# Attention phase: the diagonal of the query-key pair matrix computed by a split elementwise product and ones matmuls, at a new place in each step

A Trainium2 kernel in raw Bass, reviewed for correctness before it was run.

## The reference

~~~python
import numpy as np
import jax
import jax.numpy as jnp
def _softmax(x, axis=-1):
    return jax.nn.softmax(x, axis=axis)
def _gelu(x):
    return jax.nn.gelu(x, approximate=True)
def _silu(x):
    return jax.nn.silu(x)
def _sigmoid(x):
    return jax.nn.sigmoid(x)
def _layernorm(x, axis=-1, eps=1e-05):
    m = jnp.mean(x, axis=axis, keepdims=True)
    v = jnp.var(x, axis=axis, keepdims=True)
    return (x - m) / jnp.sqrt(v + eps)
def _scatter_add(tgt, idx, src, axis=0):
    return tgt.at[idx].add(src)
def _segment_sum(src, seg, n):
    return jax.ops.segment_sum(src, seg, n)
kernel_name = 'mk_seq_preln_d1_jaxref_r4_15a2a5'
def setup_inputs(seed: int=0):
    np.random.seed(seed)
    _w = jnp.asarray
    def _L0_attn_setup():
        import jax, jax.numpy as jnp
        import numpy as np
        H, DK, DV, GG = (16, 128, 128, 16)
        NG = DK // GG
        SCALE = DK ** (-0.5)
        EPS = 1e-05
        def _short_conv(x, w):
            K = w.shape[1]
            xp = jnp.pad(x, ((0, 0), (K - 1, 0), (0, 0)))
            y = jax.lax.conv_general_dilated(xp, jnp.transpose(w)[:, None, :], (1,), 'VALID', dimension_numbers=('NWC', 'WIO', 'NWC'), feature_group_count=w.shape[0])
            return jax.nn.silu(y)
        def _l2norm(x, eps=1e-06):
            return x * jax.lax.rsqrt(jnp.sum(x * x, -1, keepdims=True) + eps)
        def _forward(hidden_states, Wq, Wk, Wv, conv_q, conv_k, conv_v, Wf1, Wf2, Wb, A_log, dt_bias, Wg, bg, norm_w, Wo):
            B, T, D = hidden_states.shape
            q = _short_conv(hidden_states @ Wq, conv_q).reshape(B, T, H, DK)
            k = _short_conv(hidden_states @ Wk, conv_k).reshape(B, T, H, DK)
            v = _short_conv(hidden_states @ Wv, conv_v).reshape(B, T, H, DV)
            q = _l2norm(q) * SCALE
            k = _l2norm(k)
            g_grouped = (hidden_states @ Wf1 @ Wf2).reshape(B, T, H, NG)
            g_eff = -jnp.exp(A_log)[:, None] * jax.nn.softplus(g_grouped + dt_bias.reshape(H, NG))
            g_eff = jnp.repeat(g_eff, GG, axis=-1)
            beta = jax.nn.sigmoid(hidden_states @ Wb)
            def step(S, inp):
                qt, kt, vt, gt, bt = inp
                S = S * jnp.exp(gt)[..., None]
                err = jnp.einsum('bhk,bhkv->bhv', kt, S)
                delta = bt[..., None] * (vt - err)
                S = S + kt[..., None] * delta[:, :, None, :]
                ot = jnp.einsum('bhk,bhkv->bhv', qt, S)
                return (S, ot)
            tm = lambda x: jnp.moveaxis(x, 1, 0)
            S0 = jnp.zeros((B, H, DK, DV), hidden_states.dtype)
            _, o = jax.lax.scan(step, S0, (tm(q), tm(k), tm(v), tm(g_eff), tm(beta)))
            o = jnp.moveaxis(o, 0, 1)
            gate = (hidden_states @ Wg + bg).reshape(B, T, H, DV)
            y = o * jax.nn.silu(gate)
            y = y * jax.lax.rsqrt(jnp.mean(y * y, -1, keepdims=True) + EPS) * norm_w
            return y.reshape(B, T, H * DV) @ Wo
        key = jax.random.key(seed)
        ks = jax.random.split(key, 16)
        B, T, D = (2, 256, 512)
        KD, VD = (H * DK, H * DV)
        init = lambda k, sh: jax.random.normal(k, sh, jnp.float32) * 0.02
        return {'hidden_states': jax.random.normal(ks[0], (B, T, D), jnp.float32), 'Wq': init(ks[1], (D, KD)), 'Wk': init(ks[2], (D, KD)), 'Wv': init(ks[3], (D, VD)), 'conv_q': init(ks[4], (KD, 4)), 'conv_k': init(ks[5], (KD, 4)), 'conv_v': init(ks[6], (VD, 4)), 'Wf1': init(ks[7], (D, DV)), 'Wf2': init(ks[8], (DV, H * NG)), 'Wb': init(ks[9], (D, H)), 'A_log': jnp.log(jax.random.uniform(ks[10], (H,), jnp.float32, 1.0, 16.0)), 'dt_bias': jnp.zeros((H * NG,), jnp.float32), 'Wg': init(ks[11], (D, VD)), 'bg': jnp.zeros((VD,), jnp.float32), 'norm_w': jnp.ones((DV,), jnp.float32), 'Wo': init(ks[12], (VD, D))}
    _L0_attn_in = _L0_attn_setup()
    def _L0_ffn_setup():
        import jax, jax.numpy as jnp
        import numpy as np
        D_MODEL = 512
        D_FF = 352
        N_EXPERTS = 6
        TOP_K = 2
        B, S = (8, 1024)
        key = jax.random.key(seed)
        ks = jax.random.split(key, 6)
        x = jax.random.normal(ks[0], (B, S, D_MODEL), dtype=jnp.float32)
        W1 = jax.random.normal(ks[1], (N_EXPERTS, D_MODEL, D_FF), dtype=jnp.float32) * 0.02
        b1 = jax.random.normal(ks[2], (N_EXPERTS, D_FF), dtype=jnp.float32) * 0.02
        W2 = jax.random.normal(ks[3], (N_EXPERTS, D_FF, D_MODEL), dtype=jnp.float32) * 0.02
        b2 = jax.random.normal(ks[4], (N_EXPERTS, D_MODEL), dtype=jnp.float32) * 0.02
        gate_W = jax.random.normal(ks[5], (N_EXPERTS, D_MODEL), dtype=jnp.float32) * 0.02
        return {'x': x, 'gate_W': gate_W, 'W1': W1, 'b1': b1, 'W2': W2, 'b2': b2}
    _L0_ffn_in = _L0_ffn_setup()
    _d = {'L0_attn_hidden_states': _L0_attn_in['hidden_states'], 'L0_attn_Wq': _L0_attn_in['Wq'], 'L0_attn_Wk': _L0_attn_in['Wk'], 'L0_attn_Wv': _L0_attn_in['Wv'], 'L0_attn_conv_q': _L0_attn_in['conv_q'], 'L0_attn_conv_k': _L0_attn_in['conv_k'], 'L0_attn_conv_v': _L0_attn_in['conv_v'], 'L0_attn_Wf1': _L0_attn_in['Wf1'], 'L0_attn_Wf2': _L0_attn_in['Wf2'], 'L0_attn_Wb': _L0_attn_in['Wb'], 'L0_attn_A_log': _L0_attn_in['A_log'], 'L0_attn_dt_bias': _L0_attn_in['dt_bias'], 'L0_attn_Wg': _L0_attn_in['Wg'], 'L0_attn_bg': _L0_attn_in['bg'], 'L0_attn_norm_w': _L0_attn_in['norm_w'], 'L0_attn_Wo': _L0_attn_in['Wo'], 'L0_ffn_gate_W': _L0_ffn_in['gate_W'], 'L0_ffn_W1': _L0_ffn_in['W1'], 'L0_ffn_b1': _L0_ffn_in['b1'], 'L0_ffn_W2': _L0_ffn_in['W2'], 'L0_ffn_b2': _L0_ffn_in['b2']}
    _x0 = _d['L0_attn_hidden_states']
    _d['L0_attn_hidden_states'] = jax.random.normal(jax.random.fold_in(jax.random.key(seed), 1), (4, 1024, 512), dtype=_x0.dtype)
    del _x0
    return _d
def reference(L0_attn_hidden_states, L0_attn_Wq, L0_attn_Wk, L0_attn_Wv, L0_attn_conv_q, L0_attn_conv_k, L0_attn_conv_v, L0_attn_Wf1, L0_attn_Wf2, L0_attn_Wb, L0_attn_A_log, L0_attn_dt_bias, L0_attn_Wg, L0_attn_bg, L0_attn_norm_w, L0_attn_Wo, L0_ffn_gate_W, L0_ffn_W1, L0_ffn_b1, L0_ffn_W2, L0_ffn_b2):
    def _L0_attn_ref(hidden_states, Wq, Wk, Wv, conv_q, conv_k, conv_v, Wf1, Wf2, Wb, A_log, dt_bias, Wg, bg, norm_w, Wo):
        import jax, jax.numpy as jnp
        import numpy as np
        H, DK, DV, GG = (16, 128, 128, 16)
        NG = DK // GG
        SCALE = DK ** (-0.5)
        EPS = 1e-05
        def _short_conv(x, w):
            K = w.shape[1]
            xp = jnp.pad(x, ((0, 0), (K - 1, 0), (0, 0)))
            y = jax.lax.conv_general_dilated(xp, jnp.transpose(w)[:, None, :], (1,), 'VALID', dimension_numbers=('NWC', 'WIO', 'NWC'), feature_group_count=w.shape[0])
            return jax.nn.silu(y)
        def _l2norm(x, eps=1e-06):
            return x * jax.lax.rsqrt(jnp.sum(x * x, -1, keepdims=True) + eps)
        def _forward(hidden_states, Wq, Wk, Wv, conv_q, conv_k, conv_v, Wf1, Wf2, Wb, A_log, dt_bias, Wg, bg, norm_w, Wo):
            B, T, D = hidden_states.shape
            q = _short_conv(hidden_states @ Wq, conv_q).reshape(B, T, H, DK)
            k = _short_conv(hidden_states @ Wk, conv_k).reshape(B, T, H, DK)
            v = _short_conv(hidden_states @ Wv, conv_v).reshape(B, T, H, DV)
            q = _l2norm(q) * SCALE
            k = _l2norm(k)
            g_grouped = (hidden_states @ Wf1 @ Wf2).reshape(B, T, H, NG)
            g_eff = -jnp.exp(A_log)[:, None] * jax.nn.softplus(g_grouped + dt_bias.reshape(H, NG))
            g_eff = jnp.repeat(g_eff, GG, axis=-1)
            beta = jax.nn.sigmoid(hidden_states @ Wb)
            def step(S, inp):
                qt, kt, vt, gt, bt = inp
                S = S * jnp.exp(gt)[..., None]
                err = jnp.einsum('bhk,bhkv->bhv', kt, S)
                delta = bt[..., None] * (vt - err)
                S = S + kt[..., None] * delta[:, :, None, :]
                ot = jnp.einsum('bhk,bhkv->bhv', qt, S)
                return (S, ot)
            tm = lambda x: jnp.moveaxis(x, 1, 0)
            S0 = jnp.zeros((B, H, DK, DV), hidden_states.dtype)
            _, o = jax.lax.scan(step, S0, (tm(q), tm(k), tm(v), tm(g_eff), tm(beta)))
            o = jnp.moveaxis(o, 0, 1)
            gate = (hidden_states @ Wg + bg).reshape(B, T, H, DV)
            y = o * jax.nn.silu(gate)
            y = y * jax.lax.rsqrt(jnp.mean(y * y, -1, keepdims=True) + EPS) * norm_w
            return y.reshape(B, T, H * DV) @ Wo
        return _forward(hidden_states, Wq, Wk, Wv, conv_q, conv_k, conv_v, Wf1, Wf2, Wb, A_log, dt_bias, Wg, bg, norm_w, Wo)
    def _L0_ffn_ref(x, gate_W, W1, b1, W2, b2):
        import jax, jax.numpy as jnp
        import numpy as np
        D_MODEL = 512
        D_FF = 352
        N_EXPERTS = 6
        TOP_K = 2
        B, S = (8, 1024)
        gate_logits = jnp.einsum('bd,ed->be', x.mean(axis=1), gate_W)
        gate_probs = jax.nn.softmax(gate_logits, axis=-1)
        topk_vals, topk_idx = jax.lax.top_k(gate_probs, TOP_K)
        topk_vals = topk_vals / topk_vals.sum(axis=-1, keepdims=True)
        W1g = W1[topk_idx]
        b1g = b1[topk_idx]
        W2g = W2[topk_idx]
        b2g = b2[topk_idx]
        h = jnp.einsum('bsd,bkdf->bksf', x, W1g) + b1g[:, :, None, :]
        h = jax.nn.gelu(h, approximate=False)
        eo = jnp.einsum('bksf,bkfd->bksd', h, W2g) + b2g[:, :, None, :]
        return jnp.einsum('bk,bksd->bsd', topk_vals, eo)
    x = L0_attn_hidden_states
    x = x + _L0_attn_ref(_layernorm(x, axis=-1), L0_attn_Wq, L0_attn_Wk, L0_attn_Wv, L0_attn_conv_q, L0_attn_conv_k, L0_attn_conv_v, L0_attn_Wf1, L0_attn_Wf2, L0_attn_Wb, L0_attn_A_log, L0_attn_dt_bias, L0_attn_Wg, L0_attn_bg, L0_attn_norm_w, L0_attn_Wo)
    x = x + _L0_ffn_ref(_layernorm(x, axis=-1), L0_ffn_gate_W, L0_ffn_W1, L0_ffn_b1, L0_ffn_W2, L0_ffn_b2)
    return x
_drawn_inputs = setup_inputs
def setup_inputs(seed=0):
    import zlib
    import numpy as np
    out = dict(_drawn_inputs(seed))
    spreads = {'L0_attn_dt_bias': (0.0, 0.8), 'L0_attn_bg': (0.0, 0.8), 'L0_attn_norm_w': (1.0, 0.6)}
    factors = {'L0_attn_Wq': 8.0,
     'L0_attn_Wk': 8.0,
     'L0_attn_Wv': 8.0,
     'L0_attn_conv_q': 8.0,
     'L0_attn_conv_k': 8.0,
     'L0_attn_conv_v': 8.0,
     'L0_attn_Wf1': 8.0,
     'L0_attn_Wf2': 8.0,
     'L0_attn_Wb': 8.0,
     'L0_attn_A_log': 8.0,
     'L0_attn_Wg': 8.0,
     'L0_attn_Wo': 8.0,
     'L0_ffn_b1': 64.0,
     'L0_ffn_b2': 28.308,
     'L0_ffn_gate_W': 4.872,
     'L0_ffn_W1': 6.223,
     'L0_ffn_W2': 5.695}
    for name, (base, spread) in spreads.items():
        noise = np.random.default_rng([zlib.crc32(name.encode()), seed]).standard_normal(out[name].shape)
        drawn = base * np.exp(spread * noise) if base else spread * noise
        out[name] = jnp.asarray(drawn.astype(out[name].dtype))
    for name, factor in factors.items():
        out[name] = (out[name] * factor).astype(out[name].dtype)
    return out
~~~

## The kernel before

This version passed the check below.

Parts that the change does not touch are left out, as marked.

~~~python
from contextlib import ExitStack
import concourse.bass as bass
from concourse import mybir
P = 128
F32 = mybir.dt.float32
F32R = mybir.dt.float32r
I32 = mybir.dt.int32
U32 = mybir.dt.uint32
ALU = mybir.AluOpType
ACT = mybir.ActivationFunctionType
AX_X = mybir.AxisListType.X
class Step:
    def __init__(self, odd, z=None, par_z=None, z_first=False, a=None, par_a=None, m=None, par_m=None, jm=None,
                 m_first=False, b=None, par_b=None, jb=None, c=None, ends=False, e=None, he=None, je=None):
        self.odd = odd
        self.z, self.par_z, self.z_first = z, par_z, z_first
        self.a, self.par_a = a, par_a
        self.m, self.par_m, self.jm, self.m_first = m, par_m, jm, m_first
        self.b, self.par_b, self.jb = b, par_b, jb
        self.c, self.ends = c, ends
        self.e, self.he, self.je = e, he, je
class Signal:
    def __init__(self, sem, per):
        self.sem, self.per = sem, per
    def at(self, unit, k):
        return unit * self.per + k
def wait_apart(eng, sem, value, passed):
    eng.wait_ge(sem, value)
    eng.sem_inc(passed, 1)
def preln_delta_moe(nc, x, Wq, Wk, Wv, conv_q, conv_k, conv_v, Wf1, Wf2, Wb, A_log, dt_bias, Wg, bg,
                    norm_w, Wo, gate_W, W1, b1, W2, b2, out):
    B, T, D = x.shape
    H = A_log.shape[0]
    HC = Wq.shape[1]
    NG = Wf2.shape[1] // H
    GG = P // NG
    KC = D // P
    J = T // P
    UC = B * P
    TAPS = conv_q.shape[1]
    HALO = TAPS - 1
    LEVELS = 7
    SCALE = float(P) ** -0.5
    L2_EPS, LN_EPS = 1e-6, 1e-5
    E, _, FF = W1.shape
    FCH = [(0, 128), (128, 128), (256, FF - 256)]
    NF = len(FCH)
    assert HC == H * P and UC == 512 and H * NG == P and H % 2 == 0 and J % 2 == 0 and J > 2 and 256 < FF <= 384
    GRAIN = 2.0 ** 46
    assert 1 << LEVELS == P
    PRODUCTS = [(2 * UC - (2 * UC >> l), UC >> l) for l in range(LEVELS + 1)]
    PC = PRODUCTS[-1][0] + PRODUCTS[-1][1]
    y_scratch = nc.dram_tensor("y_scratch", [J, B, P, H, P], F32, kind="Internal").ap()
    beta_scratch = nc.dram_tensor("beta_scratch", [H, J, UC], F32, kind="Internal").ap()
    decay_scratch = nc.dram_tensor("decay_scratch", [H, NG, J, PC], F32, kind="Internal").ap()
    with ExitStack() as whole:
        bank = [whole.enter_context(nc.psum_tensor(f"bank{i}", [P, 512], F32)) for i in range(8)]
        ident = whole.enter_context(nc.sbuf_tensor("ident", [P, P], F32))
        ones = whole.enter_context(nc.sbuf_tensor("ones", [P, P], F32))
        ln_eps = whole.enter_context(nc.sbuf_tensor("ln_eps", [P, 1], F32))
# ... lines 61 to 64 left out
def attention(nc, ctx, env):
# ... lines 66 to 73 left out
    def sb(name, shape, dt=F32):
        return ctx.enter_context(nc.sbuf_tensor(name, shape, dt))
    def sem(name):
        return ctx.enter_context(nc.semaphore(name))
# ... lines 78 to 88 left out
    ZI = sb("ZI", [P, LEVELS - 1, UC], F32R)
# ... lines 90 to 94 left out
    HEAD_LOADS = 8
    head_loaded = sem("head_loaded")
    def load_head(sp, h, par):
# ... lines 98 to 101 left out
        for m, c in enumerate((conv_q, conv_k, conv_v)):
            sp.dma_start(taps[par][:, m, :], c[at, :]).then_inc(head_loaded, 16)
        sp.dma_start(bg_col[par][:], bg.rearrange("(c o) -> c o", o=1)[at, :]).then_inc(head_loaded, 16)
    with ExitStack() as c0:
        def sb0(name, shape, dt=F32):
            return c0.enter_context(nc.sbuf_tensor(name, shape, dt))
        def sem0(name):
            return c0.enter_context(nc.semaphore(name))
# ... lines 110 to 154 left out
        NCONST = 5 + NG
        ATANH = [2.0 / n for n in range(1, 16, 2)]
        SP_STEPS = 4 + len(ATANH)
# ... lines 158 to 189 left out
        @block.gpsimd
        def _(pool):
            nc.gpsimd.memset(ident[:], 0.0).then_inc(pool_steps, 1)
            pool.wait_ge(pool_steps, 1)
            nc.gpsimd.affine_select(out=ident[:], in_=ident[:], compare_op=ALU.not_equal, fill=1.0, base=0,
                                    pattern=[[-1, P]], channel_multiplier=1).then_inc(pool_steps, 1)
# ... lines 196 to 198 left out
            nc.gpsimd.memset(l2_eps[:], L2_EPS)
            nc.gpsimd.memset(level_mask[:], GRAIN).then_inc(pool_steps, 1)
            nc.gpsimd.memset(all_pairs[:, 1], 0.0)
            nc.gpsimd.memset(state[:], 0.0)
            pool.wait_ge(pool_steps, 3)
            nc.gpsimd.tensor_copy(ident_r[:], ident[:])
            nc.gpsimd.tensor_copy(ones_r[:], ones[:])
# ... lines 206 to 212 left out
            for l in range(LEVELS):
                half, blocks = 1 << l, P >> (l + 1)
                m = level_mask[:, l, :].rearrange("p (b m s) -> p b m s", b=B, m=blocks)
                nc.gpsimd.affine_select(out=m, in_=m, compare_op=ALU.is_ge, fill=0.0, base=0,
                                        pattern=[[0, B], [-2 * half, blocks], [0, half]],
                                        channel_multiplier=1).then_inc(pool_steps, 1)
                pool.wait_ge(pool_steps, 4 + 2 * l)
                nc.gpsimd.affine_select(out=m, in_=m, compare_op=ALU.is_ge, fill=0.0, base=half - 1,
                                        pattern=[[0, B], [2 * half, blocks], [0, half]],
                                        channel_multiplier=-1).then_inc(pool_steps, 1)
            with pool.Fori(0, J) as j:
                pool.wait_ge(decay_ready, j + 1)
                for l in range(LEVELS):
                    if l > 0:
                        pool.wait_ge(products_ready, j * LEVELS + l)
                    (at, n), (to, _) = PRODUCTS[l:l + 2]
                    pair = decay[:, at:at + n].rearrange("p (m two) -> p m two", two=2)
# ... lines 230 to 282 left out
        def _(act):
# ... lines 284 to 293 left out
            def chunk(j, first):
                for k in range(KC):
                    act.wait_ge(x_transposed, j * KC + (k + 1))
                    nc.scalar.activation(xT[:, k, bass.ds(j * UC, UC)], bank[k][:], ACT.Copy).then_inc(xT_ready, 1)
                act.wait_ge(beta_logits_done, j + 1)
                if not first:
                    act.wait_ge(beta_steps, j * 2 - 1)
                nc.scalar.activation(b_exp[:], bank[5][0:H, :], ACT.Exp, scale=-1.0).then_inc(beta_exp_ready, 1)
                act.wait_ge(f1_done, j + 1)
                nc.scalar.activation(f1_sb[:], bank[4][:], ACT.Copy).then_inc(f1_ready, 1)
                if not first:
                    decays(j - 1)
# ... lines 306 to 325 left out
        def _(pe):
            pe.wait_ge(pool_steps, 2)
            pe.wait_ge(consts_loaded, 16 * NCONST)
            with pe.Fori(0, J // 2) as jj:
                for p in range(2):
# ... lines 331 to 346 left out
                    pe.wait_ge(f1_ready, j + 1)
                    nc.tensor.matmul(bank[6][:], wf2[:], f1_sb[:], start=True, stop=True).then_inc(f2_done, 1)
    pre = sb("pre", [P, 3, B, HALO + P])
    conv = sb("conv", [P, 3, B, P])
    silu = sb("silu", [P, 2, UC])
    v_u = sb("v_u", [P, UC])
    gate = sb("gate", [P, UC])
    squares = sb("squares", [P, 2, UC], F32R)
    squares_rest = sb("squares_rest", [P, 2, UC], F32R)
    rnorm = sb("rnorm", [P, 2, UC])
    decay_u = [sb(f"decay_u{p}", [P, PC]) for p in range(2)]
    beta_u = sb("beta_u", [P, UC])
    q_hat, k_hat = silu[:, 0], silu[:, 1]
    KQ = sb("KQ", [P, 2, UC])
    KQ_scan = sb("KQ_scan", [P, 2, UC])
    KR = sb("KR", [P, UC])
    X = [sb(f"X{p}", [P, UC], F32R) for p in range(2)]
# ... lines 364 to 372 left out
    y_sq = sb("y_sq", [P, UC])
    y_rn = sb("y_rn", [P, UC])
    y_out = y_rn
    REFINEMENTS = 2
    dve_waits_passed, pool_waits_passed = sem("dve_waits_passed"), sem("pool_waits_passed")
    unit_loaded = signal("unit_loaded", 32)
    y_stored = sem("y_stored")
    qk_projected = signal("qk_projected", 2)
    v_projected = signal("v_projected", 1)
    gate_projected = signal("gate_projected", 1)
    sums_done = signal("sums_done", 2)
    diag_done = signal("diag_done", 1)
    level_done = signal("level_done", LEVELS)
    z_done = signal("z_done", LEVELS - 1)
    x_done = signal("x_done", LEVELS - 1)
    t_done = signal("t_done", LEVELS - 1)
    k_transposed = signal("k_transposed", 1)
    u_done = signal("u_done", 1)
    product_done = signal("product_done", REFINEMENTS)
    correction_done = signal("correction_done", REFINEMENTS)
    o_state_done = signal("o_state_done", 1)
    delta_done = signal("delta_done", 1)
    o_done = signal("o_done", 1)
    s_done = signal("s_done", 1)
    y_sums_done = signal("y_sums_done", 1)
# ... lines 398 to 404 left out
    hats_ready = signal("hats_ready", 1)
    unit_ready = signal("unit_ready", 1)
    scaled = signal("scaled", LEVELS)
    pairs_ready = signal("pairs_ready", LEVELS + 1)
    t1_ready = signal("t1_ready", 1)
    x1_ready = signal("x1_ready", 1)
# ... lines 411 to 414 left out
    scan_ready = signal("scan_ready", 1)
    pairs_kept = signal("pairs_kept", 1)
    silu_ready = signal("silu_ready", 2)
    squares_ready = signal("squares_ready", 2)
# ... lines 419 to 434 left out
    def wait(eng, sig, unit, k):
        eng.wait_ge(sig.sem, sig.at(unit, k))
    def cols(b):
        return slice(b * P, (b + 1) * P)
    def half_cols(b):
# ... lines 440 to 470 left out
    def _(sp):
# ... lines 472 to 483 left out
        for u in range(1, H * J):
            h, j = u // J, u % J
            if j == 2 and 1 <= h < H - 1:
                load_next(h, h % 2)
            wait(sp, unit_ready, u - 1, 1)
            if u >= 2:
                wait(sp, keys_scaled, u - 2, LEVELS)
# ... lines 491 to 493 left out
    def _(pe):
        def step(s):
            z, a, m, b, c = s.z, s.a, s.m, s.b, s.c
            def project(w, ks):
# ... lines 498 to 501 left out
                if ks[0] == 0:
                    if w == 0 and s.z_first:
                        pe.wait_ge(head_loaded, z * (16 * HEAD_LOADS // J) + 16 * HEAD_LOADS)
                    if w == 0:
                        if m is not None:
                            wait(pe, v_pre_ready, m, 1)
                        elif a is not None:
                            wait(pe, qk_pre_ready, a, 1)
                    elif w == 1:
                        if b is not None:
                            wait(pe, gate_ready, b, 1)
                        elif a is not None:
                            wait(pe, qk_pre_ready, a, 2)
                    elif w == 2:
                        if a is not None:
                            wait(pe, qk_pre_ready, a, 1)
                        else:
                            wait(pe, v_pre_ready, b, 1)
                    elif a is not None:
                        wait(pe, qk_pre_ready, a, 2)
                    else:
                        wait(pe, gate_ready, c, 1)
                for k in ks:
                    last = nc.tensor.matmul(bank[w % 2][:], weights[par][:, w, k, :],
                                            xT[:, k, u % J * UC:(u % J + 1) * UC], start=k == 0, stop=k == KC - 1)
                if ks[-1] == KC - 1:
                    last.then_inc(done.sem, 1)
            def diagonal():
                if m is None:
                    return
                wait(pe, unit_ready, m, 1)
                if b is not None:
                    wait(pe, k_rows_ready, b, 1)
                for i in range(B):
                    last = nc.tensor.matmul(bank[4][:, cols(i)], KR[:, cols(i)], q_hat[:, cols(i)], start=True, stop=True)
                last.then_inc(diag_done.sem, 1)
            def level(l):
                if m is None:
                    return
                if l == 0:
                    wait(pe, unit_ready, m, 1)
                else:
                    wait(pe, scaled, m, l)
                    wait(pe, keys_scaled, m, l)
                    wait(pe, pairs_ready, m, l)
                to = bank[3 + l % 2][:].rearrange("p (k b m s) -> p k b m s", k=2, b=B, s=1 << l)
                for i in range(B):
                    last = nc.tensor.matmul(to[:, :, i], KR[:, cols(i)], halves(KQ[:, :, cols(i)], l, 1),
                                            start=True, stop=True)
                last.then_inc(level_done.sem, 1)
            def transpose_pairs():
                if m is None:
                    return
                wait(pe, pairs_ready, m, 2)
                if b is not None:
                    wait(pe, x_ready, b, LEVELS - 1)
                for i in range(B):
                    last = nc.tensor.matmul(bank[5][:, cols(i)], pairs[:, 0, cols(i)], ident_r[:], start=True, stop=True)
                last.then_inc(t_done.sem, 1)
            def inverse_z(l):
# ... lines 562 to 567 left out
                for i in range(B):
                    last = nc.tensor.matmul(bank[5][:, half_cols(i)], pairs[:, l, cols(i)], halves(T_inv[:, cols(i)], l, 0),
                                            start=True, stop=True)
                last.then_inc(z_done.sem, 1)
            def inverse_xt(l):
# ... lines 573 to 577 left out
                else:
                    wait(pe, x1_ready, b, 1)
                    if a is not None:
                        wait(pe, sums_taken, a - 1, 2)
                    if c is not None and c >= 1:
                        pe.wait_ge(y_sums_free, c)
                if l < LEVELS - 1:
# ... lines 585 to 592 left out
            def sums(which):
# ... lines 594 to 603 left out
                nc.tensor.matmul(bank[2][:], ones_r[:], squares_rest[:, which, :], start=False,
                                 stop=True).then_inc(sums_done.sem, 1)
            def apply_inverse(u, to):
                for i in range(B):
# ... lines 608 to 638 left out
            def refine(u, n):
                if u is None:
                    return
                if n == 0:
                    wait(pe, pairs_kept, u, 1)
                    wait(pe, delta_ready, u, 1)
                else:
# ... lines 646 to 655 left out
            def output():
# ... lines 657 to 659 left out
                for i in range(B):
                    last = nc.tensor.matmul(bank[6][:, cols(i)], delta[:, cols(i)], pairs_scan[c % 2][:, 1, cols(i)],
                                            start=False, stop=i == B - 1, skip_group_check=True)
                last.then_inc(o_done.sem, 1)
            def next_state():
                if c is None:
                    return
                for i in range(B):
                    last = nc.tensor.matmul(bank[7][:, cols(i)], k_rows[c % 2][:, cols(i)], delta[:, cols(i)], start=True,
                                            stop=True)
                last.then_inc(s_done.sem, 1)
            def transpose_keys():
                if m is None:
                    return
                wait(pe, keys_scaled, m, LEVELS)
                wait(pe, pairs_ready, m, LEVELS)
                for i in range(B):
                    last = nc.tensor.transpose(bank[4][:, cols(i)], KR[:, cols(i)], ident[:])
                last.then_inc(k_transposed.sem, 1)
            def y_sums():
                if c is None:
                    return
                if a is not None:
                    wait(pe, sums_taken, a, 2)
                wait(pe, y_sq_ready, c, 1)
                nc.tensor.matmul(bank[2][:], mean_ones[:], y_sq[:], start=True, stop=True).then_inc(y_sums_done.sem, 1)
            correct_by_residual(0)
            project(2, (0, 1))
            inverse_z(1)
            project(2, (2,))
            diagonal()
            level(0)
            inverse_xt(1)
            refine(c, 1)
            project(2, (3,))
            inverse_z(2)
            level(1)
            project(3, (0,))
            inverse_xt(2)
            correct_by_residual(1)
            project(3, (1,))
            inverse_z(3)
            project(3, (2,))
            level(2)
            inverse_xt(3)
            output()
            project(3, (3,))
# ... lines 707 to 736 left out
    def _(dve):
        dve.sem_inc(state_ready.sem, 1)
        def step(s):
# ... lines 740 to 761 left out
            def scale(l):
# ... lines 763 to 765 left out
                if l == 0:
                    wait(dve, unit_ready, m, 1)
                else:
                    wait(dve, scaled, m, l)
                blocks = UC >> (l + 1)
                pair = products(1 - s.odd, l).rearrange("p (m two) -> p m two", two=2)
                second_halves = halves(KQ[:], l, 1)
                nc.vector.tensor_tensor(second_halves, second_halves,
                                        pair[:, :, 0:1].unsqueeze(1).to_broadcast([P, 2, blocks, 1 << l]),
                                        ALU.mult).then_inc(scaled.sem, 1)
            def keep_diagonal():
                if m is None:
                    return
                wait_apart(dve, diag_done.sem, diag_done.at(m, 1), dve_waits_passed)
                if b is not None:
                    wait_apart(dve, pairs_kept.sem, pairs_kept.at(b, 1), dve_waits_passed)
                nc.vector.copy_predicated(by_batch(all_pairs[:, 1]), on_each_batch(ident[:].bitcast(I32)),
                                          by_batch(bank[4][:])).then_inc(pairs_ready.sem, 1)
            def keep_pairs(l):
                if m is None:
                    return
                src = bank[3 + l % 2][:].rearrange("p (k m s) -> p k m s", k=2, s=1 << l)
                mask = level_mask[:, l].rearrange("p (m s) -> p m s", s=1 << l)
                wait_apart(dve, pairs_ready.sem, pairs_ready.at(m, l + 1), dve_waits_passed)
                nc.vector.copy_predicated(halves(all_pairs[:], l, 1),
                                          mask.bitcast(I32).unsqueeze(1).to_broadcast([P, 2, UC >> (l + 1), 1 << l]), src)
                if b is not None:
                    if l == 0:
                        wait(dve, x1_ready, b, 1)
                        wait(dve, t_done, b, 1)
                    else:
                        wait(dve, z_done, b, l)
                nc.vector.scalar_tensor_tensor(halves(pairs[:, l], l, 1), src[:, 0], 1.0 / GRAIN, mask, ALU.mult,
                                               ALU.mult).then_inc(pairs_ready.sem, 1)
            def first_inverse():
                if m is None:
# ... lines 802 to 831 left out
            def next_state():
# ... lines 833 to 837 left out
                else:
                    wait(dve, chunk_decay_ready, c, 1)
                    for i in range(B):
                        last = nc.vector.scalar_tensor_tensor(state[:, cols(i)], state[:, cols(i)], chunk_decay[c % 2][:, i:i + 1],
                                                              bank[7][:, cols(i)], ALU.mult, ALU.add)
                    last.then_inc(state_ready.sem, 1)
            def keep_chunk_decay():
# ... lines 845 to 853 left out
            def hats():
                if a is None:
                    return
                wait(dve, rnorm_ready, a, 2)
                nc.vector.tensor_tensor(k_hat, silu[:, 1], rnorm[:, 1], ALU.mult)
                nc.vector.scalar_tensor_tensor(q_hat, silu[:, 0], SCALE, rnorm[:, 0], ALU.mult,
                                               ALU.mult).then_inc(hats_ready.sem, 1)
            def unit_inputs():
# ... lines 862 to 864 left out
                wait(dve, hats_ready, a, 1)
                if m is not None:
                    wait(dve, k_transposed, m, 1)
                nc.vector.tensor_tensor(KR[:], k_hat, beta_u[:], ALU.mult)
                if m is not None:
                    wait(dve, scan_ready, m, 1)
                decay = products(s.odd, 0)
                nc.vector.scalar_tensor_tensor(KQ[:, 0], k_hat, -1.0, decay, ALU.mult, ALU.mult)
                nc.vector.tensor_tensor(KQ[:, 1], q_hat, decay, ALU.mult).then_inc(unit_ready.sem, 1)
            halo(m, s.m_first, b, v_conv_steps, TAPS - 1, slice(2, 3), v_halo_ready)
            correct_delta(0)
            add_identity_to_z(1)
            keep_diagonal()
            scale(0)
            keep_pairs(0)
            normalised_output()
            take_residual(c, 1)
            add_identity_to_z(2)
            convolve(0, (1,))
            scale(1)
            keep_pairs(1)
            convolve(0, (2,))
            correct_delta(1)
            add_identity_to_z(3)
            scale(2)
            keep_pairs(2)
            convolve(0, (3,))
            convolve(1, (1,))
            gated_output()
            add_identity_to_z(4)
# ... lines 895 to 916 left out
    def _(act):
        def step(s):
            z, a, m, b, c, e = s.z, s.a, s.m, s.b, s.c, s.e
            def take_projection(w):
# ... lines 921 to 928 left out
                nc.scalar.activation(pre[:, w, :, HALO:HALO + P], by_batch(bank[w % 2][:]),
                                     ACT.Copy).then_inc(ready.sem, 1)
            def first_tap(w):
                u, before, par = (z, a, s.par_z) if w < 2 else (m, b, s.par_m)
# ... lines 933 to 938 left out
                if before is not None:
                    if w < 2:
                        wait(act, squares_rest_ready, before, w + 1)
                    else:
                        wait(act, v_silu_ready, before, 1)
                nc.scalar.activation(conv[:, w], pre[:, w, :, 0:P], ACT.Copy,
                                     scale=taps[par][:, w, 0:1]).then_inc(tapped.sem, 1)
            def silu_squares(w):
                if a is None:
                    return
                wait(act, qk_conv_steps, a, (w + 1) * (TAPS - 1))
                if w == 0 and m is not None:
                    wait(act, diag_done, m, 1)
                    wait(act, unit_ready, m, 1)
                nc.scalar.activation(silu[:, w], conv[:, w].rearrange("p b t -> p (b t)"),
                                     ACT.Silu).then_inc(silu_ready.sem, 1)
                wait(act, silu_ready, a, w + 1)
                nc.scalar.activation(squares[:, w], silu[:, w], ACT.Square).then_inc(squares_ready.sem, 1)
            def silu_v():
                if b is None:
                    return
                wait(act, v_conv_steps, b, TAPS - 1)
                nc.scalar.activation(v_u[:], conv[:, 2].rearrange("p b t -> p (b t)"),
                                     ACT.Silu).then_inc(v_silu_ready.sem, 1)
            def silu_gate():
                if b is None:
                    return
                wait(act, gate_projected, b, 1)
                nc.scalar.activation(gate[:], bank[1][:], ACT.Silu, bias=bg_col[s.par_b][:, 0:1]).then_inc(gate_ready.sem, 1)
            def inverse_norm(w):
                if a is None:
                    return
                wait(act, sums_done, a, w + 1)
                if w == 0 and m is not None:
                    wait(act, unit_ready, m, 1)
                nc.scalar.activation(rnorm[:, w], bank[2][:], ACT.Ln, bias=l2_eps[:, 0:1]).then_inc(sums_taken.sem, 1)
                wait(act, sums_taken, a, w + 1)
                nc.scalar.activation(rnorm[:, w], rnorm[:, w], ACT.Exp, scale=-0.5).then_inc(rnorm_ready.sem, 1)
            def take_t(l):
                if b is None:
                    return
                wait(act, t_done, b, l + 1)
                nc.scalar.activation(halves(T_inv[:], l, 0), bank[5][:, 0:UC // 2].rearrange("p (m s) -> p m s", s=1 << l),
                                     ACT.Copy).then_inc(t_ready.sem, 1)
            def take_x(l):
                if b is None:
                    return
                wait(act, x_done, b, l)
                nc.scalar.activation(halves(X[b % 2][:], l, 1), bank[2][:, 0:UC // 2].rearrange("p (m s) -> p m s", s=1 << l),
                                     ACT.Copy).then_inc(x_ready.sem, 1)
            def take_right_side():
                if b is None:
                    return
                wait(act, u_done, b, 1)
                nc.scalar.activation(U_r[:], bank[7][:], ACT.Copy).then_inc(u_ready.sem, 1)
                nc.scalar.activation(U_sb[:], bank[7][:], ACT.Copy).then_inc(u_kept.sem, 1)
            def take_delta():
                if b is None:
                    return
                wait(act, delta_done, b, 1)
                nc.scalar.activation(delta[:], bank[7][:], ACT.Copy).then_inc(delta_ready.sem, 1)
            def square_output():
                if c is None:
# ... lines 1002 to 1004 left out
            def keep_scaled():
# ... lines 1006 to 1008 left out
                if b is not None:
                    wait(act, o_state_done, b, 1)
                nc.scalar.activation(KQ_scan[:], KQ[:], ACT.Copy).then_inc(scan_ready.sem, 1)
            def keep_rows():
                if m is None:
                    return
                wait(act, k_transposed, m, 1)
                nc.scalar.activation(k_rows[m % 2][:], bank[4][:], ACT.Copy).then_inc(k_rows_ready.sem, 1)
            def keep_all_pairs():
                if m is None:
                    return
                wait(act, pairs_ready, m, LEVELS + 1)
                nc.scalar.activation(pairs_scan[m % 2][:], all_pairs[:], ACT.Copy).then_inc(pairs_kept.sem, 1)
            def inverse_rms():
                if c is None:
                    return
                if c >= 1:
                    act.wait_ge(y_stored, 16 * c)
                wait(act, y_sums_done, c, 1)
                nc.scalar.activation(y_rn[:], bank[2][:], ACT.Ln, bias=ln_eps[:, 0:1]).then_inc(y_sums_free, 1)
                act.wait_ge(y_sums_free, c + 1)
                nc.scalar.activation(y_rn[:], y_rn[:], ACT.Exp, scale=-0.5).then_inc(y_rn_ready.sem, 1)
            def store_output():
                if e is None:
                    return
                wait(act, y_ready, e, 1)
                act.dma_start(y_scratch[s.je, :, :, s.he, :].rearrange("b v t -> v b t"),
                              by_batch(y_out[:])).then_inc(y_stored, 16)
            silu_v()
            take_t(1)
            take_x(1)
            store_output()
            take_projection(2)
            first_tap(2)
            take_t(2)
            take_x(2)
            take_t(3)
            take_x(3)
            silu_squares(0)
            square_output()
            silu_gate()
            take_t(4)
# ... lines 1051 to 1069 left out
        act.wait_ge(y_stored, 16 * H * J)
    @block.gpsimd
    def _(pool):
        def scale_keys(u, odd, l):
            if l == 0:
                wait_apart(pool, unit_ready.sem, unit_ready.at(u, 1), pool_waits_passed)
            else:
                wait_apart(pool, scaled.sem, scaled.at(u, l), pool_waits_passed)
                wait_apart(pool, keys_scaled.sem, keys_scaled.at(u, l), pool_waits_passed)
            wait_apart(pool, level_done.sem, level_done.at(u, l + 1), pool_waits_passed)
            first_halves = halves(KR[:], l, 0)
            second = products(odd, l).rearrange("p (m two) -> p m two", two=2)[:, :, 1:2]
            nc.gpsimd.tensor_tensor(first_halves, first_halves, second.to_broadcast([P, UC >> (l + 1), 1 << l]),
                                    ALU.mult).then_inc(keys_scaled.sem, 1)
        def squares_left(u, w):
            if u is None:
                return
            wait_apart(pool, silu_ready.sem, silu_ready.at(u, w + 1), pool_waits_passed)
            nc.gpsimd.tensor_tensor(conv[:, w].rearrange("p b t -> p (b t)"), silu[:, w], silu[:, w],
                                    ALU.mult).then_inc(square_ready.sem, 1)
            wait_apart(pool, square_ready.sem, square_ready.at(u, w + 1), pool_waits_passed)
            wait_apart(pool, squares_ready.sem, squares_ready.at(u, w + 1), pool_waits_passed)
            nc.gpsimd.tensor_tensor(squares_rest[:, w], conv[:, w].rearrange("p b t -> p (b t)"), squares[:, w],
                                    ALU.subtract).then_inc(squares_rest_ready.sem, 1)
        def first_x(u, before):
            wait_apart(pool, pairs_ready.sem, pairs_ready.at(u, 2), pool_waits_passed)
            if before is not None:
                wait_apart(pool, correction_done.sem, correction_done.at(before, REFINEMENTS), pool_waits_passed)
            nc.gpsimd.tensor_tensor(X[u % 2][:], pairs[:, 0], ident_each[:], ALU.add).then_inc(x1_ready.sem, 1)
        def step(s):
            if s.m is None:
                squares_left(s.a, 0)
                squares_left(s.a, 1)
                return
            for l in range(LEVELS):
                if l >= LEVELS - 2:
                    squares_left(s.a, l - (LEVELS - 2))
                scale_keys(s.m, 1 - s.odd, l)
                if l == 1:
                    first_x(s.m, s.c)
        walk(pool, step)
def mixture(nc, ctx, env):
    (x, Wo, gate_W, W1, b1, W2, b2, out, y_scratch, bank, ident, ones, ln_eps) = (env[n] for n in (
        "x", "Wo", "gate_W", "W1", "b1", "W2", "b2", "out", "y_scratch", "bank", "ident", "ones", "ln_eps"))
    (B, T, D, H, KC, J, E, FF, FCH, NF, LN_EPS) = (env[n] for n in (
        "B", "T", "D", "H", "KC", "J", "E", "FF", "FCH", "NF", "LN_EPS"))
    TOP = 2
    HALVES = T // 512
    GROUPS = HALVES * TOP * NF
    LAST = FCH[-1][1]
    BIAS_ROW = LAST
    assert LAST < P and LAST % 32 == 0
    QUARTERS = 4
    HQ = H // QUARTERS
    SUM_AT, LOGITS_AT, EXPS_AT, SPREAD_AT = 0, min(1, J - 2), min(2, J - 2), J - 2
    def sb(name, shape, dt=F32):
        return ctx.enter_context(nc.sbuf_tensor(name, shape, dt))
    def sem(name):
        return ctx.enter_context(nc.semaphore(name))
# ... lines 1129 to 1186 left out
    EXPERT_LOADS = 16 * TOP * 3
    FIRST_LOADS = 16 * 3
    ROUTE_STEPS = 7
    block = ctx.enter_context(nc.Block())
    @block.sync
    def _(sp):
# ... lines 1193 to 1198 left out
        def load_experts(b):
# ... lines 1200 to 1204 left out
            for n, e in enumerate(chosen):
                at = bass.ds(e, 1)
                sp.dma_start(w1[:, n], W1[at].rearrange("a (k p) f -> p (a k) f", p=P)).then_inc(first_loaded[n], 16)
                sp.dma_start(b1_col[:, n, 0:2], b1[at, 0:256].rearrange("a (c p) -> p (a c)", p=P),
                             allow_slow_non_contiguous=True).then_inc(first_loaded[n], 16)
                sp.dma_start(b1_col[0:LAST, n, 2:3], b1[at, 256:FF].rearrange("a p -> p a"),
                             allow_slow_non_contiguous=True).then_inc(first_loaded[n], 16)
            for n, e in enumerate(chosen):
                at = bass.ds(e, 1)
                sp.dma_start(w2[:, n, 0:2], W2[at, 0:256, :].rearrange("a (c p) d -> p (a c) d", p=P)).then_inc(experts_loaded, 16)
                sp.dma_start(w2[0:LAST, n, 2], W2[at, 256:FF, :].rearrange("a p d -> (a p) d")).then_inc(experts_loaded, 16)
                sp.dma_start(w2[BIAS_ROW:BIAS_ROW + 1, n, 2], b2[at, :]).then_inc(experts_loaded, 16)
        load_tile(0, 0)
        wo_rows = Wo.rearrange("(h v) d -> v h d", v=P)
# ... lines 1219 to 1221 left out
        for k in range(KC):
            sp.dma_start(gate_w[:, k, :], gate_W.rearrange("e (k p) -> p k e", p=P)[:, k, :],
                         allow_slow_non_contiguous=True).then_inc(gate_loaded, 16)
        for j in range(2, J):
            load_tile(0, j)
# ... lines 1227 to 1233 left out
    def _(pe):
# ... lines 1235 to 1261 left out
        def spread_share(b):
            pe.wait_ge(share_ready, b + 1)
            nc.tensor.matmul(bank[7][:, 0:TOP], ones[0:1, :], share[:], start=True, stop=True).then_inc(share_spread, 1)
        def widen(b, t, n, c):
            g = (t * TOP + n) * NF + c
# ... lines 1267 to 1316 left out
    def _(dve):
        def take_tile(b, j):
# ... lines 1319 to 1328 left out
            if n >= 2:
                dve.wait_ge(xn_transposed, n - 1)
            nc.vector.tensor_scalar(xn[p][:], x1[b % 2][:, j], mv[:, 0:1], rstd[:], ALU.subtract, ALU.mult).then_inc(xn_ready, 1)
        def sum_tokens(b):
            dve.wait_ge(xnT_ready, b * J + J)
# ... lines 1334 to 1397 left out
    def _(act):
# ... lines 1399 to 1404 left out
        def take_transposed(b, j):
            act.wait_ge(xn_transposed, b * J + j + 1)
            nc.scalar.activation(xnT[b % 2][:, :, j * P:(j + 1) * P], bank[2 + j % 2][:].rearrange("p (k t) -> p k t", k=KC),
                                 ACT.Copy).then_inc(xnT_ready, 1)
        def exponents(b):
            act.wait_ge(route_steps, b * ROUTE_STEPS + 3)
# ... lines 1411 to 1447 left out
_INS = ["hidden_states", "Wq", "Wk", "Wv", "conv_q", "conv_k", "conv_v", "Wf1", "Wf2", "Wb", "A_log", "dt_bias", "Wg",
        "bg", "norm_w", "Wo"]
_INS = ["L0_attn_" + n for n in _INS] + ["L0_ffn_" + n for n in ("gate_W", "W1", "b1", "W2", "b2")]
def kernel(**inputs):
# ... lines 1452 to 1457 left out
    for name in _INS:
        a = _np.ascontiguousarray(inputs[name])
        arrays[f"in_{name}"] = a
        args.append(nc.dram_tensor(f"in_{name}", a.shape, _mybir.dt.from_np(a.dtype), kind="ExternalInput").ap())
    shape = inputs["L0_attn_hidden_states"].shape
    args.append(nc.dram_tensor("out_0", shape, _mybir.dt.from_np(_np.dtype("float32")), kind="ExternalOutput").ap())
# ... lines 1464 to 1467 left out
~~~

## The change

The diagonal of the query-key pair matrix only needs one dot product per token, so four full fp32 matmuls per unit are wasteful. GpSimd now forms `KR * q_hat` elementwise, ScalarE rounds it to float32r, and GpSimd takes the remainder. Two float32r matmuls against `ones_r` then sum over the partitions into `bank[4]`. The stage borrows `rnorm[:, 1]`, `squares[:, 1]` and `squares_rest[:, 1]` while they are idle, and it moves later in the step so that `level(0)` no longer waits behind it.

~~~diff
--- before.py
+++ after.py
@@ -381,8 +381,11 @@
     v_projected = signal("v_projected", 1)
     gate_projected = signal("gate_projected", 1)
     sums_done = signal("sums_done", 2)
     diag_done = signal("diag_done", 1)
+    diag_product_ready = signal("diag_product_ready", 1)
+    diag_rounded = signal("diag_rounded", 1)
+    diag_rest_ready = signal("diag_rest_ready", 1)
     level_done = signal("level_done", LEVELS)
     z_done = signal("z_done", LEVELS - 1)
     x_done = signal("x_done", LEVELS - 1)
     t_done = signal("t_done", LEVELS - 1)
@@ -528,23 +531,22 @@
                     last.then_inc(done.sem, 1)
             def diagonal():
                 if m is None:
                     return
-                wait(pe, unit_ready, m, 1)
+                wait(pe, diag_rest_ready, m, 1)
                 if b is not None:
                     wait(pe, k_rows_ready, b, 1)
-                for i in range(B):
-                    last = nc.tensor.matmul(bank[4][:, cols(i)], KR[:, cols(i)], q_hat[:, cols(i)], start=True, stop=True)
-                last.then_inc(diag_done.sem, 1)
+                nc.tensor.matmul(bank[4][:], ones_r[:], squares[:, 1, :], start=True, stop=False)
+                nc.tensor.matmul(bank[4][:], ones_r[:], squares_rest[:, 1, :], start=False, stop=True).then_inc(diag_done.sem, 1)
             def level(l):
                 if m is None:
                     return
                 if l == 0:
                     wait(pe, unit_ready, m, 1)
                 else:
                     wait(pe, scaled, m, l)
                     wait(pe, keys_scaled, m, l)
-                    wait(pe, pairs_ready, m, l)
+                    wait(pe, pairs_ready, m, max(l, 2))
                 to = bank[3 + l % 2][:].rearrange("p (k b m s) -> p k b m s", k=2, b=B, s=1 << l)
                 for i in range(B):
                     last = nc.tensor.matmul(to[:, :, i], KR[:, cols(i)], halves(KQ[:, :, cols(i)], l, 1),
                                             start=True, stop=True)
@@ -686,12 +688,12 @@
             correct_by_residual(0)
             project(2, (0, 1))
             inverse_z(1)
             project(2, (2,))
-            diagonal()
             level(0)
             inverse_xt(1)
             refine(c, 1)
+            diagonal()
             project(2, (3,))
             inverse_z(2)
             level(1)
             project(3, (0,))
@@ -776,18 +778,19 @@
             def keep_diagonal():
                 if m is None:
                     return
                 wait_apart(dve, diag_done.sem, diag_done.at(m, 1), dve_waits_passed)
-                if b is not None:
-                    wait_apart(dve, pairs_kept.sem, pairs_kept.at(b, 1), dve_waits_passed)
                 nc.vector.copy_predicated(by_batch(all_pairs[:, 1]), on_each_batch(ident[:].bitcast(I32)),
                                           by_batch(bank[4][:])).then_inc(pairs_ready.sem, 1)
             def keep_pairs(l):
                 if m is None:
                     return
                 src = bank[3 + l % 2][:].rearrange("p (k m s) -> p k m s", k=2, s=1 << l)
                 mask = level_mask[:, l].rearrange("p (m s) -> p m s", s=1 << l)
-                wait_apart(dve, pairs_ready.sem, pairs_ready.at(m, l + 1), dve_waits_passed)
+                if l >= 1:
+                    wait_apart(dve, pairs_ready.sem, pairs_ready.at(m, l + 1), dve_waits_passed)
+                elif b is not None:
+                    wait_apart(dve, pairs_kept.sem, pairs_kept.at(b, 1), dve_waits_passed)
                 nc.vector.copy_predicated(halves(all_pairs[:], l, 1),
                                           mask.bitcast(I32).unsqueeze(1).to_broadcast([P, 2, UC >> (l + 1), 1 << l]), src)
                 if b is not None:
                     if l == 0:
@@ -873,13 +876,13 @@
                 nc.vector.tensor_tensor(KQ[:, 1], q_hat, decay, ALU.mult).then_inc(unit_ready.sem, 1)
             halo(m, s.m_first, b, v_conv_steps, TAPS - 1, slice(2, 3), v_halo_ready)
             correct_delta(0)
             add_identity_to_z(1)
-            keep_diagonal()
             scale(0)
             keep_pairs(0)
             normalised_output()
             take_residual(c, 1)
+            keep_diagonal()
             add_identity_to_z(2)
             convolve(0, (1,))
             scale(1)
             keep_pairs(1)
@@ -952,9 +955,17 @@
                     wait(act, unit_ready, m, 1)
                 nc.scalar.activation(silu[:, w], conv[:, w].rearrange("p b t -> p (b t)"),
                                      ACT.Silu).then_inc(silu_ready.sem, 1)
                 wait(act, silu_ready, a, w + 1)
+                if w == 1 and m is not None:
+                    wait(act, diag_done, m, 1)
                 nc.scalar.activation(squares[:, w], silu[:, w], ACT.Square).then_inc(squares_ready.sem, 1)
+            def round_diagonal():
+                if m is None:
+                    return
+                wait(act, sums_done, m, 2)
+                wait(act, diag_product_ready, m, 1)
+                nc.scalar.activation(squares[:, 1], rnorm[:, 1], ACT.Copy).then_inc(diag_rounded.sem, 1)
             def silu_v():
                 if b is None:
                     return
                 wait(act, v_conv_steps, b, TAPS - 1)
@@ -970,8 +981,10 @@
                     return
                 wait(act, sums_done, a, w + 1)
                 if w == 0 and m is not None:
                     wait(act, unit_ready, m, 1)
+                if w == 1 and m is not None:
+                    wait(act, diag_rest_ready, m, 1)
                 nc.scalar.activation(rnorm[:, w], bank[2][:], ACT.Ln, bias=l2_eps[:, 0:1]).then_inc(sums_taken.sem, 1)
                 wait(act, sums_taken, a, w + 1)
                 nc.scalar.activation(rnorm[:, w], rnorm[:, w], ACT.Exp, scale=-0.5).then_inc(rnorm_ready.sem, 1)
             def take_t(l):
@@ -1034,8 +1047,9 @@
                 wait(act, y_ready, e, 1)
                 act.dma_start(y_scratch[s.je, :, :, s.he, :].rearrange("b v t -> v b t"),
                               by_batch(y_out[:])).then_inc(y_stored, 16)
             silu_v()
+            round_diagonal()
             take_t(1)
             take_x(1)
             store_output()
             take_projection(2)
@@ -1090,8 +1104,15 @@
             wait_apart(pool, square_ready.sem, square_ready.at(u, w + 1), pool_waits_passed)
             wait_apart(pool, squares_ready.sem, squares_ready.at(u, w + 1), pool_waits_passed)
             nc.gpsimd.tensor_tensor(squares_rest[:, w], conv[:, w].rearrange("p b t -> p (b t)"), squares[:, w],
                                     ALU.subtract).then_inc(squares_rest_ready.sem, 1)
+        def diagonal_product(u):
+            wait_apart(pool, unit_ready.sem, unit_ready.at(u, 1), pool_waits_passed)
+            nc.gpsimd.tensor_tensor(rnorm[:, 1], KR[:], q_hat, ALU.mult).then_inc(diag_product_ready.sem, 1)
+        def diagonal_left(u):
+            wait_apart(pool, diag_product_ready.sem, diag_product_ready.at(u, 1), pool_waits_passed)
+            wait_apart(pool, diag_rounded.sem, diag_rounded.at(u, 1), pool_waits_passed)
+            nc.gpsimd.tensor_tensor(squares_rest[:, 1], rnorm[:, 1], squares[:, 1], ALU.subtract).then_inc(diag_rest_ready.sem, 1)
         def first_x(u, before):
             wait_apart(pool, pairs_ready.sem, pairs_ready.at(u, 2), pool_waits_passed)
             if before is not None:
                 wait_apart(pool, correction_done.sem, correction_done.at(before, REFINEMENTS), pool_waits_passed)
@@ -1100,8 +1121,10 @@
             if s.m is None:
                 squares_left(s.a, 0)
                 squares_left(s.a, 1)
                 return
+            diagonal_product(s.m)
+            diagonal_left(s.m)
             for l in range(LEVELS):
                 if l >= LEVELS - 2:
                     squares_left(s.a, l - (LEVELS - 2))
                 scale_keys(s.m, 1 - s.odd, l)
~~~

## The check

The check is the build for the chip, then a run in the instruction-level simulator with its race detector on. The run must end, and the outputs must be finite and agree with the reference within bounds. The ways it can end:

A. it passes
B. a data race: two accesses to the same memory (SBUF, PSUM or DRAM) that nothing orders, a PSUM bank conflict among them
C. a semaphore race: a wait that different increments can meet, or an increment or clear that is not ordered with a wait and can change what the wait sees
D. deadlock or hang: instructions wait on each other for ever, whether the build finds the cycle, the simulator stops, or the run times out
E. NaN or inf turns up in an output or on the way
F. wrong values: finite, but they differ from the reference by more than the check allows
G. a read of memory that was never written or still holds another tile's data, or an access out of bounds
H. the build refuses the kernel: no space, an operand or instruction that the hardware rules do not allow, or a check of the builder such as low-precision accumulation
I. the chip stops the program with an error

## The review, before the run

**Arithmetic.** Old `bank[4]` held `KR^T q_hat` per batch, and only entry [t,t] was kept. New `bank[4]` holds the column sum of `KR*q_hat` on every partition. `keep_diagonal` selects with `ident`, so the same entry is taken. The rounded part plus remainder is the scheme `sums` already uses. Shapes are all [128, 512], and the float32r producers match existing ones. Safe.

**`rnorm[:, 1]`.** `hats` reads it before `unit_ready(m)`, and `diagonal_product` waits for `unit_ready(m)`. The next writer, `inverse_norm(1)`, waits for `diag_rest_ready(m)`, which follows both readers. Safe.

**`squares[:, 1]`, `squares_rest[:, 1]`.** `round_diagonal` waits for `sums_done(m, 2)`, so the PE reads for the norm are over. The later `Square` waits for `diag_done(m)`. `squares_left(a, 1)` waits for `squares_ready(a, 2)`, which follows that. Safe.

**`KR`, `q_hat`.** `scale_keys(m, 0)` follows `diagonal_left`, which waits for the product. `silu_squares(0)` still waits for `diag_done(m)`. Safe.

**`bank[4]`.** `diagonal` keeps its `k_rows_ready(b)` wait. `level(1)` writes this bank and now waits for `max(l, 2)`. The new count per unit is `keep_pairs(0)` = 1, `keep_diagonal` = 2, `keep_pairs(1)` = 3, so 2 means the bank has been read. `level(2)` at 2 still implies `keep_pairs(0)` has left bank 3. `transpose_pairs` and `first_x` at 2 are merely later than needed. The total stays 8, so `keep_all_pairs` at `LEVELS + 1` holds.

**`bank[3]` at `level(0)`.** It no longer sits behind `diagonal`'s `k_rows_ready(b)` wait, but that wait concerns bank 4. It keeps `unit_ready(m)`, which DVE raises at the end of the previous step, presumably after `keep_pairs(6)`. The omitted lines leave a little doubt.

**Deadlock.** The new chain is `unit_ready(m)`, Pool product, ACT rounding, Pool remainder, PE `diagonal`, DVE `keep_diagonal`. ACT reaches `round_diagonal` after only `silu_v`, whose input should come from the previous step. PE runs `refine(c, 1)` before `diagonal`, and DVE runs `take_residual(c, 1)` before `keep_diagonal`, so the orders agree. No cycle found.

**`all_pairs`: least trust.** The wait for ACT's `keep_all_pairs(b)` moved properly to `keep_pairs(0)`, now the unit's first writer. The order between the DVE writers is the problem.

`keep_pairs(0)` writes `halves(all_pairs[:], 0, 1)`, the odd columns of both slots. `keep_diagonal` then writes all 512 columns of `all_pairs[:, 1]`. The two access patterns share 256 columns per partition, although the masks select different elements.

The old code separated each such pair with `wait_apart(dve, pairs_ready.sem, pairs_ready.at(m, l + 1), dve_waits_passed)`. Source banks are covered by `scale(l)`'s waits and `pairs[:, l]` differs per level, so that wait appears to serve only DVE against DVE on `all_pairs`. It stands even though other DVE instructions lie between the writers. The kernel likewise waits on its own engine in `scale`, `hats`/`unit_inputs` and Ln/Exp.

After the change, `keep_pairs(0)` raises `pairs_ready.at(m, 1)` and nothing waits for that value before `keep_diagonal`. Its only wait is `diag_done(m, 1)`. Traced back, that reaches `diag_rest_ready`, `diag_rounded`, `unit_ready`, `k_rows_ready(b)` and earlier PE work. `inverse_xt(1)` and `refine(c, 1)` should depend on `add_identity_to_z(1)` and `correct_delta(0)`, both ahead of `keep_pairs(0)`. `take_residual(c, 1)` waits for PE, which again does not depend on `keep_pairs(0)`. For m = 0 those stages are empty and the two predicated copies sit close together.

The Trainium skill's Vector engine page says the pipeline drain is no data-visibility fence between instructions on that engine. If the detector demands a semaphore for same-engine overlaps, as the old waits suggest, this pair is reported. If it trusts DVE program order, the version probably passes.

Chances: A 27, B 60, C 3, D 4, E 1, F 3, G 1, H 1, I 0.

Forecast: B.

## The result

The version failed with a data race.

~~~text
RaceCondition: Single-core race (core 0)
WRITE(all_pairs) without proper synchronization with prior op WRITE(all_pairs) which is DVE instruction #233, but this WRITE is only synchronized with DVE instructions through #230.
Prior Instruction I-31865 : DVE CopyPredicated out=[dt.float32@all_pairs_set+1:[[1024, 128], [2, 512]]] in=[dt.int32@level_mask_set:[[1792, 128], [0, 2], [1, 256]], dt.float32@bank3_set:[[512, 128], [1, 512]]] 
Current Instruction I-31869 : DVE CopyPredicated out=[dt.float32@all_pairs_set+512:[[1024, 128], [1, 512]]] in=[dt.int32@ident_set:[[128, 128], [0, 4], [1, 128]], dt.float32@bank4_set:[[512, 128], [1, 512]]]  update:S[pairs_ready]++1
~~~

## The repair

A later version passed the same check. Against the failing version:

~~~diff
--- before.py
+++ after.py
@@ -773,18 +773,19 @@
                 pair = products(1 - s.odd, l).rearrange("p (m two) -> p m two", two=2)
                 second_halves = halves(KQ[:], l, 1)
                 nc.vector.tensor_tensor(second_halves, second_halves,
                                         pair[:, :, 0:1].unsqueeze(1).to_broadcast([P, 2, blocks, 1 << l]),
                                         ALU.mult).then_inc(scaled.sem, 1)
             def keep_diagonal():
                 if m is None:
                     return
                 wait_apart(dve, diag_done.sem, diag_done.at(m, 1), dve_waits_passed)
+                wait_apart(dve, pairs_ready.sem, pairs_ready.at(m, 1), dve_waits_passed)
                 nc.vector.copy_predicated(by_batch(all_pairs[:, 1]), on_each_batch(ident[:].bitcast(I32)),
                                           by_batch(bank[4][:])).then_inc(pairs_ready.sem, 1)
             def keep_pairs(l):
                 if m is None:
                     return
                 src = bank[3 + l % 2][:].rearrange("p (k m s) -> p k m s", k=2, s=1 << l)
                 mask = level_mask[:, l].rearrange("p (m s) -> p m s", s=1 << l)
                 if l >= 1:
                     wait_apart(dve, pairs_ready.sem, pairs_ready.at(m, l + 1), dve_waits_passed)
~~~

## Why

The fault is the order of two DVE writes to `all_pairs` within one unit. The change moves `keep_diagonal()` from before `scale(0)` and `keep_pairs(0)` to after `take_residual(c, 1)`, so the first two writers of the unit swap places.

In the passing version `keep_diagonal` wrote first and raised `pairs_ready` to `at(m, 1)`. Then `keep_pairs(0)` waited through `wait_apart(dve, pairs_ready.sem, pairs_ready.at(m, l + 1), dve_waits_passed)`, which at l = 0 is that same value. That wait ordered the pair.

The change keeps the wait only under `if l >= 1:`. At l = 0 that is right, because `keep_pairs(0)` is now the first writer, and it takes over the `pairs_kept` wait for the previous unit. But `keep_diagonal` became the second writer and received no wait on the first. Its only remaining wait is `diag_done.at(m, 1)`.

The tool's operands match these two calls:

- The prior write is `all_pairs_set+1:[[1024, 128], [2, 512]]`, masked by `level_mask` from `bank3`. This is `keep_pairs(0)`: offsets 1, 3, …, 1023 of each partition, the odd columns of both slots.
- The current write is `all_pairs_set+512:[[1024, 128], [1, 512]]`, masked by `ident` from `bank4`. This is `keep_diagonal`: offsets 512 to 1023.

The patterns share the odd offsets 513 to 1023, which is 256 columns. The wait on `diag_done` leads back through PE, GpSimd and ACT only to earlier DVE work. The tool puts that at instruction #230, while the prior write is #233. DVE program order is not accepted as synchronisation.

The repair adds one line to `keep_diagonal`: `wait_apart(dve, pairs_ready.sem, pairs_ready.at(m, 1), dve_waits_passed)`. With eight increments per unit, `at(m, 1)` is 8m + 1. That value is raised by the `scalar_tensor_tensor` in `keep_pairs(0)`, which stands directly after the offending copy on the same queue. The later pairs already rely on the same form: `keep_pairs(2)` waits for the `scalar_tensor_tensor` of `keep_pairs(1)`. The producer is earlier in DVE order, so the wait cannot deadlock.

The repair therefore adds a real ordering and does not merely hide the report. The version with it passed the whole check.

The rest of the change has no part in this fault. The split product, the borrowed `rnorm`, `squares` and `squares_rest` buffers, the `max(l, 2)` wait for `bank[4]` and the new signals all stand unchanged in the version that passed.

The evidence does not show whether the failing version would have given right values, since the race stopped it.

## On a chip

Harm on a chip looks unlikely but is not excluded. By the code, the two masks select different elements (row t−1 against row t in column t), and the `scalar_tensor_tensor` of `keep_pairs(0)` always stands between the two copies; the Trainium skill's Vector engine page reports that one intervening DVE op removed the stale reads it measured. Those measurements are of read-after-write, and nothing shown says how a predicated copy treats unselected elements or covers two overlapping writes.

## The review in hindsight

The review was right in letter and place. The deciding step was to ask what the old `wait_apart(dve, pairs_ready.sem, pairs_ready.at(m, l + 1), dve_waits_passed)` protected. It concluded that the wait "appears to serve only DVE against DVE on `all_pairs`", and then looked for its counterpart after the swap. Tracing `diag_done(m, 1)` back and finding no path to `keep_pairs(0)` left only the question whether the detector trusts DVE program order, and the 256 shared columns agree with the tool's access patterns.

One small flaw: "the two predicated copies sit close together" for m = 0 leaves out the `scalar_tensor_tensor` that always lies between them. It does not matter to the detector, but it may matter to how dangerous the overlap would be on a chip.

## What to carry to other kernels

When a change swaps two writers of one buffer on DVE, as here, the wait between them must move to the writer that is now second, unless a wait that DVE still passes between the two, or an explicit drain there, already covers the writer that is now first; dropping it from the new first writer is only half of the edit. This check's race detector does not accept DVE program order for overlapping writes, and it compares access patterns, so masks that select disjoint elements do not help. For the moved instruction, trace each remaining wait back and see whether any of them reaches the instruction that now comes just before it on the buffer.
